# A change to a kernel

A Trainium2 kernel in raw Bass. Each change is traced through the code before it is run; then its result is given, and at the end why.

## The inputs

From the reference program:

~~~python
kernel_name = 'mk_metaformer_d2_conv_nhwc512_r4_d45907'
~~~

The reference program's inputs, by name, type and shape:

~~~text
x: float32 [8, 24, 24, 128]
L0_conv_wq_w: float32 [16, 128]
L0_conv_wq_b: float32 [16]
L0_conv_wk_w: float32 [16, 128]
L0_conv_wk_b: float32 [16]
L0_conv_wv_w: float32 [16, 128]
L0_conv_wv_b: float32 [16]
L0_conv_out_w: float32 [128, 16]
L0_conv_out_b: float32 [128]
L0_conv_w_bias_table: float32 [24, 24]
L0_ffn_router: float32 [128, 8]
L0_ffn_shared_gate: float32 [128, 64]
L0_ffn_shared_up: float32 [128, 64]
L0_ffn_shared_down: float32 [64, 128]
L0_ffn_W_gate: float32 [8, 128, 64]
L0_ffn_W_up: float32 [8, 128, 64]
L0_ffn_W_down: float32 [8, 64, 128]
L1_conv_Wq: float32 [128, 16]
L1_conv_Wk: float32 [128, 16]
L1_conv_Wv: float32 [128, 128]
L1_conv_gamma: float32 [1]
L1_ffn_switch_w: float32 [16, 128]
L1_ffn_switch_b: float32 [16]
L1_ffn_expert_w: float32 [16, 128, 128]
L1_ffn_expert_b: float32 [16, 128]
~~~

## The kernel

This version passes the check below. Parts that the changes do not touch are left out, as marked.

~~~python
from contextlib import ExitStack
import concourse.bass as bass
from concourse import mybir
F32 = mybir.dt.float32
F32R = mybir.dt.float32r
BF16 = mybir.dt.bfloat16
I32 = mybir.dt.int32
ALU = mybir.AluOpType
ACT = mybir.ActivationFunctionType
AX = mybir.AxisListType
B, S, C = 8, 24, 128
SS = S * S
N = B * SS
P = 128
NT = N // P
HID = 16
G96 = 4 * S
T96 = SS // G96
E2, H2 = 8, 64
NB2 = E2 // 2 + 1
E1 = 16
CAP = int(1.2 * N / E1)
SR = P
SLOTS = E1 * 3 * SR
GT = 9
CH = 3 * P
HALF = SS // 2
NB_SS = -(-SS // P)
EPS_C, EPS_T = 1e-6, 1e-5
K_ID, K_TRI, K_ONE, K_DIAG, K_SEL, K_SGN, K_PRI, K_EB = 0, 128, 256, 384, 480, 992, 994, 1026
K_N = K_EB + 16
K_COLS = K_N + NT
class Steps:
    def __init__(self, eng, sem):
        self.eng, self.sem, self.base, self.n = eng, sem, 0, 0
    def did(self, ins):
        ins.then_inc(self.sem, 1)
        self.n += 1
    def wait(self):
        self.eng.wait_ge(self.sem, self.base + self.n)
    def enter(self, i, per):
        self.start, self.per = self.base + self.n, per
        self.base, self.n = self.start + i * per, 0
    def leave(self, trips):
        assert self.n == self.per, (self.n, self.per)
        self.base, self.n = self.start + trips * self.per, 0
def metaformer_kernel(nc, A, out):
    ctx = ExitStack()
    with ctx:
        def sb(name, shape, dt=F32):
            return ctx.enter_context(nc.sbuf_tensor(name, shape, dt))
        early, early_sems = ExitStack(), []
        def sem(name):
            early_sems.append(early.enter_context(nc.semaphore(name)))
            return early_sems[-1]
        def sems(name, n=2):
            return [sem(f"{name}{j}") for j in range(n)]
        def late_sem(name):
            return ctx.enter_context(nc.semaphore(name))
        def late_sems(name, n=2):
            return [late_sem(f"{name}{j}") for j in range(n)]
        R = sb("R", [P, NT, C])
# ... lines 63 to 65 left out
        NG = NT // GT
# ... lines 67 to 75 left out
        psum = [ctx.enter_context(nc.psum_tensor(f"ps{j}", [P, 1024], F32)) for j in range(4)]
        bank = [psum[j // 2][:, (j % 2) * 512:(j % 2) * 512 + 512] for j in range(8)]
        slots = nc.dram_tensor("slots", [2 * SLOTS + N, C], F32, kind="Internal").ap()
        def norm_stats(d, src, n, p, rows, eps, var_ok, mean=0.5):
            for t in range(n):
                ins = nc.vector.bn_stats(st[p][:rows, t, :], src[:, t, :])
            norm_moments(d, ins, n, p, rows, eps, var_ok, mean)
        def norm_moments(d, ins, n, p, rows, eps, var_ok, mean=0.5):
            moments(d, ins, st[p][:rows, 0:n, :], sm[p], n, rows, eps, var_ok, mean)
# ... lines 85 to 99 left out
        NORM_STEPS = 7
        def norm_rstd(n, p, rows, rstd_ok):
            nc.gpsimd.tensor_tensor(rstd[p][:rows, :n], sm[p][:rows, 5, :n], neg_half[:rows, :n],
                                    ALU.pow).then_inc(rstd_ok, 1)
        def norm_apply(src, n, p, rows, xn_ok):
            for t in range(n):
                ins = nc.vector.tensor_scalar(xn[p][:rows, t, :], src[:, t, :], sm[p][:rows, 4, t:t + 1],
                                              rstd[p][:rows, t:t + 1], ALU.subtract, ALU.mult)
            ins.then_inc(xn_ok, 1)
# ... lines 109 to 125 left out
        W_QK, W_V = wcol, wcol + C
# ... lines 127 to 130 left out
        def lsb(name, shape, dt=F32):
            return local.enter_context(nc.sbuf_tensor(name, shape, dt))
# ... lines 133 to 135 left out
        xall = stage1.enter_context(nc.sbuf_tensor("xall", [G96, B * T96, C], F32))
        NB1 = B * T96
        st1 = stage1.enter_context(nc.sbuf_tensor("st1", [G96, NB1, 6], F32))
        sm1 = stage1.enter_context(nc.sbuf_tensor("sm1", [G96, 4, NB1], F32))
        rstd1 = stage1.enter_context(nc.sbuf_tensor("rstd1", [G96, NB1], F32))
        half1 = stage1.enter_context(nc.sbuf_tensor("half1", [G96, 2 * T96], F32))
        scaled = [stage1.enter_context(nc.sbuf_tensor(f"scaled{j}", [G96, T96 * 3 * HID], F32)) for j in range(2)]
        centre = stage1.enter_context(nc.sbuf_tensor("centre", [P, P], F32))
        wc = stage1.enter_context(nc.sbuf_tensor("wc", [C, 3 * HID], F32))
        xaT = [wide0[:, p * SS:(p + 1) * SS] for p in range(2)]
        KB = (4, 5, 6)
# ... lines 147 to 181 left out
                def add_bias(b):
                    pool.wait_ge(scl_ok, b + 1)
                    nc.gpsimd.tensor_tensor(kvq[:, b], scaled[b % 2][:].rearrange("p (t d) -> p t d", t=T96),
                                            bkvq[:].rearrange("p (t d) -> p t d", t=T96), ALU.add).then_inc(kvq_ok, 1)
# ... lines 186 to 217 left out
                def scale(b):
                    dve.wait_ge(rstd_ok, b // 2 + 1)
                    dve.wait_ge(kvq_ps, b + 1)
                    if b >= 2:
                        dve.wait_ge(kvq_ok, b - 1)
                    nc.vector.tensor_tensor(scaled[b % 2][:].rearrange("p (t d) -> p t d", t=T96),
                                            bank[KB[b % 3]][:G96, :T96 * 3 * HID].rearrange("p (t d) -> p t d", t=T96),
                                            rstd1[:, T96 * b:T96 * (b + 1)].unsqueeze(2).to_broadcast([G96, T96, 3 * HID]),
                                            ALU.mult).then_inc(scl_ok, 1)
# ... lines 227 to 240 left out
                def transposes1(b):
                    p = b % 2
                    pe.wait_ge(xa_in[b], 16)
                    if b >= 2:
                        pe.wait_ge(xaT_ok, b - 1)
                    for t in range(T96):
                        last = nc.tensor.transpose(
                            psum[p][:, (t // 3) * 512 + (t % 3) * G96:(t // 3) * 512 + (t % 3) * G96 + G96],
                            xall[:, T96 * b + t, :], ident[:G96, :G96])
                    last.then_inc(xaT_ps, 1)
                def project(b):
                    pe.wait_ge(xaT_ok, b + 1)
                    if b >= 3:
                        pe.wait_ge(scl_ok, b - 2)
                    o = bank[KB[b % 3]]
                    for t in range(T96):
                        last = nc.tensor.matmul(o[:G96, t * 3 * HID:(t + 1) * 3 * HID],
                                                xaT[b % 2][:, t * G96:(t + 1) * G96], wc[:],
                                                start=True, stop=True)
                    last.then_inc(kvq_ps, 1)
# ... lines 261 to 273 left out
                def copy1(b):
                    act.wait_ge(xaT_ps, b + 1)
                    if b >= 2:
                        act.wait_ge(kvq_ps, b - 1)
                    nc.scalar.activation(xaT[b % 2].rearrange("c (h n) -> c h n", h=2),
                                         psum[b % 2][:].rearrange("c (h n) -> c h n", h=2)[:, :, :HALF],
                                         ACT.Copy).then_inc(xaT_ok, 1)
# ... lines 281 to 286 left out
        TD = T96 * HID
# ... lines 288 to 297 left out
        TOK = (6, 7, 0, 1)
# ... lines 299 to 301 left out
        def btd(a):
            return a[:].rearrange("p b (t d) -> p b t d", t=T96)
        def half(a, h):
            return a[:, 4 * h:4 * h + 4].rearrange("p b (t d) -> p b t d", t=T96)
# ... lines 306 to 313 left out
                def stats3(n):
                    dve.wait_ge(tok_ok, n + 1)
                    for t in range(3 * n, 3 * n + 3):
                        ins = nc.vector.bn_stats(st[t // GT][:, t % GT, :], R[:, t, :])
                    if n % 3 == 2:
                        norm_moments(f, ins, GT, n // 3, P, EPS_T, var3, mean=-0.5 if n < 6 else 0.5)
# ... lines 320 to 387 left out
            def _(pool):
                nc.gpsimd.memset(ytok[:, :2 * SS], 1.0).then_inc(ones2, 1)
                for g in range(NG):
                    pool.wait_ge(var3, g + 1)
                    norm_rstd(GT, g, P, rs3)
                    if g < 2:
                        pool.wait_ge(rs3, g + 1)
                        nc.gpsimd.tensor_tensor(nmr3[g][:], sm[g][:, 4, :], rstd[g][:], ALU.mult).then_inc(nm3, 1)
# ... lines 396 to 441 left out
        BEFORE = 2
        var5, rs5, xn5, dve5, k0 = (late_sem(n) for n in "var5 rs5 xn5 dve5 k0".split())
        V = [sb(f"V{p}", [P, NB_SS, C + 1]) for p in range(2)]
        Q = [sb(f"Q{p}", [97, NB_SS * P], F32R) for p in range(3)]
        K = [sb(f"K{p}", [97, NB_SS * P], F32R) for p in range(3)]
# ... lines 447 to 460 left out
        CB = [0, 1, 4, 5, 6, 7]
        TB = 4
        TH = NT // 2
        EARLY = TH // TB
# ... lines 465 to 470 left out
        def wide(c):
            return c[:].unsqueeze(2).to_broadcast([P, TH, E2])
        def first_max(d, v, oh, tmp, m):
            pri = konst[:, K_PRI:K_PRI + E2].unsqueeze(1).to_broadcast([P, TH, E2])
            d.did(nc.vector.tensor_tensor(tmp[:], v, wide(m), ALU.is_equal))
            d.wait()
            d.did(nc.vector.tensor_tensor(tmp[:], tmp[:], pri, ALU.mult))
            d.wait()
            d.did(nc.vector.tensor_reduce(m[:], tmp[:], AX.X, ALU.max))
            d.wait()
            d.did(nc.vector.tensor_tensor(oh[:], tmp[:], wide(m), ALU.is_equal))
            d.wait()
# ... lines 483 to 495 left out
        def weigh(d, h):
            d.eng.wait_ge(ex3, h + 1)
            d.did(nc.vector.tensor_reduce(col[0][:], ex8[h], AX.X, ALU.add))
            d.wait()
            d.did(nc.vector.reciprocal(col[1][:], col[0][:]))
            d.did(nc.vector.tensor_tensor(w8[1][:], w8[0][:], ex8[h], ALU.mult))
            d.wait()
            nc.vector.tensor_tensor(weights[:, h * TH:(h + 1) * TH], w8[1][:], wide(col[1]),
                                    ALU.mult).then_inc(spl3, 1)
        with nc.Block() as block:
            @block.gpsimd
            def _(pool):
                nc.gpsimd.memset(wd[H2:P, NB2 - 1, :], 0.0).then_inc(wz3, 1)
                pool.wait_ge(wz3, 1)
                nc.gpsimd.memset(cT[:].bitcast(F32), 0.0).then_inc(cz3, 1)
            @block.vector
            def _(dve):
                def apply(g):
                    dve.wait_ge(rs3, g + 1)
                    dve.wait_ge(tr3, 3 * (g - 1))
                    for t in range(GT):
                        ins = nc.vector.tensor_scalar(xn[g % 2][:, t, :], R[:, GT * g + t, :], sm[g][:, 4, t:t + 1],
                                                      rstd[g][:, t:t + 1], ALU.subtract, ALU.mult)
                        if t % 3 == 2:
                            ins.then_inc(xn3[g % 2], 1)
                def low_halves3(g):
                    for u in range(3 * g, 3 * g + 3):
                        dve.wait_ge(xt3, u + 1)
                        at = slice(CH * u, CH * (u + 1))
                        nc.vector.tensor_tensor(xTL[:, at], bank[CB[u % 6]][:, :CH], xTH[:, at].bitcast(F32),
                                                ALU.subtract).then_inc(xl3, 1)
                def keep_logits(g):
                    u = 3 * g + 2
                    dve.wait_ge(lm3[u % 2], u // 2 + 1)
                    nc.vector.tensor_copy(lg2[:, GT * g:GT * (g + 1), :],
                                          bank[2 + g % 2][:, :GT * E2].rearrange("p (t e) -> p t e", e=E2)
                                          ).then_inc(lg3[g % 2], 1)
# ... lines 533 to 562 left out
                def logits(i, u):
                    q = u % 2
                    pe.wait_ge(xt3, 6 * i + u + 1)
                    if u % 3 == 0 and i:
                        pe.wait_ge(lg3[u // 3], i)
                    for t in range(3):
                        k = 3 * (u % 3) + t
                        last = nc.tensor.matmul(bank[2 + u // 3][:, k * E2:(k + 1) * E2], xTf[q][:, t * P:(t + 1) * P],
                                                rt2[:], start=True, stop=True)
                    last.then_inc(lm3[q], 1)
# ... lines 573 to 586 left out
            def _(dve):
                d = Steps(dve, dve3b)
                d.n = TOP2_STEPS
                choose(d, 1)
                weigh(d, 1)
                for b in range(NT // TB):
                    dve.wait_ge(cH3, b + 1)
                    at = slice(b * TB * P, (b + 1) * TB * P)
                    nc.vector.tensor_tensor(cT[32:32 + E2, at], bank[b % 8][:E2, :], cT[0:E2, at].bitcast(F32),
                                            ALU.subtract).then_inc(cL3, 1)
            @block.scalar
            def _(act):
                def high_weights(first, end):
                    for b in range(first, end):
                        act.wait_ge(cps3, b + 1)
                        nc.scalar.activation(cT[0:E2, b * TB * P:(b + 1) * TB * P], bank[b % 8][:E2, :],
                                             ACT.Copy).then_inc(cH3, 1)
                act.wait_ge(cz3, 1)
                high_weights(0, EARLY)
                act.wait_ge(sl3, 2)
                nc.scalar.activation(ex8[1], d8[1], ACT.Exp).then_inc(ex3, 1)
                high_weights(EARLY, NT // TB)
            @block.tensor
            def _(pe):
                for b in range(NT // TB):
                    if b == EARLY:
                        pe.wait_ge(spl3, 2)
                    if b >= 8:
                        pe.wait_ge(cL3, b - 7)
                    for t in range(TB):
                        last = nc.tensor.transpose(bank[b % 8][:E2, t * P:(t + 1) * P], weights[:, b * TB + t, :], ident)
                    last.then_inc(cps3, 1)
# ... lines 619 to 626 left out
        ZFILLS = SLOTS // (SR * 12) + NT // 12
        TRIPS = N // CH // 2
        UB = 2 * NB2
        UPT = 2 * (NB2 - 1)
        UPS = NB2 - 1
        def use(i, u):
            return u % 2, NB2 * i + u // 2
        def rows(k):
            return P if k < NB2 - 1 else H2
# ... lines 636 to 655 left out
            def _(sp):
                sp.wait_ge(z4, 1)
                for k in range(SLOTS // (SR * 12)):
                    sp.dma_start(slots[k * SR * 12:(k + 1) * SR * 12, :].rearrange("(p t) c -> p t c", t=12),
                                 zrow[:SR]).then_inc(zf4, 16)
                for k in range(NT // 12):
                    first = SLOTS + k * P * 12
                    sp.dma_start(slots[first:first + P * 12, :].rearrange("(p t) c -> p t c", t=12),
                                 zrow[:]).then_inc(zf4, 16)
                sp.wait_ge(zf4, 16 * ZFILLS)
            @block.tensor
            def _(pe):
                def tokens(i, u):
                    return bass.ds(CH * (2 * i + u // NB2), CH)
                def product3(o, w, at, emptied=None):
                    nc.tensor.matmul(o, gu_w[0][:, w], xTH[:, at], start=True, stop=False)
                    nc.tensor.matmul(o, gu_w[0][:, w], xTL[:, at], start=False, stop=False)
                    if emptied is not None:
                        pe.wait_ge(t_ok, emptied)
                    return nc.tensor.matmul(o, gu_w[1][:, w], xTH[:, at], start=False, stop=True)
                def feed(i, u):
                    q, n = use(i, u)
                    k = u % NB2
                    pe.wait_ge(s_ok[q], n)
                    if any(v % NB2 == NB2 - 1 for v in (u - 2, u + UB - 2)):
                        pe.wait_ge(h_ok[q], n)
                    emptied = UPT * i + (NB2 - 1) * (u // NB2) + k if k < NB2 - 1 else None
                    product3(bank[q][:, :CH], slice(2 * k * P, (2 * k + 1) * P), tokens(i, u), emptied
                             ).then_inc(g_ps[q], 1)
                    if k < NB2 - 1:
                        nc.tensor.matmul(bank[4][:, :CH], sel[:, k * P:(k + 1) * P], cT[:, tokens(i, u)],
                                         start=True, stop=True).then_inc(cb_ps, 1)
                        pe.wait_ge(h_ok[q], n)
                        product3(bank[2 + q][:, :CH], slice((2 * k + 1) * P, (2 * k + 2) * P),
                                 tokens(i, u)).then_inc(u_ps[q], 1)
                def down(i, u):
                    q, n = use(i, u)
                    k, p = u % NB2, u // NB2
                    if k == 0:
                        pe.wait_ge(yS[p], i)
                    pe.wait_ge(h_ok[q], n + 1)
                    nc.tensor.matmul(bank[5 + p][:, :CH], wd[:, k, :], h4[q][:],
                                     start=k == 0, stop=k == NB2 - 1).then_inc(dn[q], 1)
                def back(i, p):
                    pe.wait_ge(yS[p], i + 1)
                    if p == 0:
                        pe.wait_ge(R_ok, 2 * i)
                    else:
                        pe.wait_ge(R_ok, 2 * i + 1)
                    for t in range(3):
                        last = nc.tensor.transpose(bank[7][:, t * P:(t + 1) * P], y4[p][:, t * P:(t + 1) * P], ident)
                    last.then_inc(zt[p], 1)
                def trip(i, first, final):
                    for u in range(UB):
                        if u + 1 < UB:
                            feed(i, u + 1)
                        elif not final:
                            feed(i + 1, 0)
                        down(i, u)
                        if u == 1 and not first:
                            back(i - 1, 1)
                        if u == NB2 + 1:
                            back(i, 0)
                pe.wait_ge(wz3, 1)
                feed(0, 0)
                trip(0, True, False)
                with pe.Fori(1, TRIPS - 1) as i:
                    trip(i, False, False)
                trip(TRIPS - 1, False, True)
                back(TRIPS - 1, 1)
            @block.scalar
            def _(act):
                def silu(i, u):
                    q, n = use(i, u)
                    r = rows(u % NB2)
                    act.wait_ge(g_ps[q], n + 1)
                    act.wait_ge(h_ok[q], n)
                    nc.scalar.activation(s4[q][:r], bank[q][:r, :CH], ACT.Silu).then_inc(s_ok[q], 1)
                def trip(i, final):
                    for u in range(UB):
                        if u + 1 < UB:
                            silu(i, u + 1)
                        elif not final:
                            silu(i + 1, 0)
                        if u % NB2 == NB2 - 1:
                            p = u // NB2
                            q, n = use(i, u)
                            act.wait_ge(dn[q], n + 1)
                            act.wait_ge(zt[p], i)
                            nc.scalar.activation(y4[p][:], bank[5 + p][:, :CH], ACT.Copy).then_inc(yS[p], 1)
                silu(0, 0)
                trip(0, False)
                with act.Fori(1, TRIPS - 1) as i:
                    trip(i, False)
                trip(TRIPS - 1, True)
            @block.vector
            def _(dve):
                d = Steps(dve, t_ok)
                def residual(i, p):
                    dve.wait_ge(zt[p], i + 1)
                    at = bass.ds(6 * i + 3 * p, 3)
                    nc.vector.tensor_tensor(R[:, at, :], R[:, at, :], bank[7][:, :CH].rearrange("p (t c) -> p t c", c=C),
                                            ALU.add).then_inc(R_ok, 1)
                def trip(i, first, final):
                    for u in range(UB):
                        q, n = use(i, u)
                        k = u % NB2
                        r = rows(k)
                        dve.wait_ge(s_ok[q], n + 1)
                        if k < NB2 - 1:
                            dve.wait_ge(cb_ps, UPT * i + (NB2 - 1) * (u // NB2) + k + 1)
                            d.did(nc.vector.tensor_tensor(t4[q][:], bank[4][:, :CH], s4[q][:], ALU.mult))
                            d.wait()
                            dve.wait_ge(u_ps[q], UPS * i + sum(v % 2 == q and v % NB2 < NB2 - 1 for v in range(u + 1)))
                            dve.wait_ge(dn[q], n)
                            nc.vector.tensor_tensor(h4[q][:], bank[2 + q][:, :CH], t4[q][:],
                                                    ALU.mult).then_inc(h_ok[q], 1)
                        else:
                            dve.wait_ge(dn[q], n)
                            nc.vector.tensor_tensor(h4[q][:r], bank[q][r:2 * r, :CH], s4[q][:r],
                                                    ALU.mult).then_inc(h_ok[q], 1)
                        if u == 2 and not first:
                            residual(i - 1, 1)
                        if u == NB2 + 2:
                            residual(i, 0)
                        if final:
                            ahead(u)
                def ahead(u):
                    if u < 6:
                        g = u // 3
                        for t in range(3 * (u % 3), 3 * (u % 3) + 3):
                            ins = nc.vector.bn_stats(st[g][:, t, :], R[:, GT * g + t, :])
                        if u % 3 == 2:
                            norm_moments(f, ins, GT, g, P, EPS_C, var5)
                    elif u < 9:
                        if u == 6:
                            dve.wait_ge(rs5, 1)
                        for t in range(3 * (u - 6), 3 * (u - 6) + 3):
                            ins = nc.vector.tensor_scalar(xn[0][:, t, :], R[:, t, :], sm[0][:, 4, t:t + 1],
                                                          rstd[0][:, t:t + 1], ALU.subtract, ALU.mult)
                        if u == 8:
                            ins.then_inc(xn5, 1)
                f = Steps(dve, dve5)
                trip(0, True, False)
                with dve.Fori(1, TRIPS - 1) as i:
                    d.enter(i - 1, UPT)
                    trip(i, False, False)
                d.leave(TRIPS - 2)
                trip(TRIPS - 1, False, True)
                residual(TRIPS - 1, 1)
        local.close()
        GN = GT * P
        JB = [(k * P, min(P, SS - k * P)) for k in range(NB_SS)]
        PT = pt_tiles
        PT_AT = [0, P - SS % P]
        hT, lT = wide1, wide2
        gidx = sb("gidx", [P, NT], I32)
        prob = sb("prob", [P, NT])
        local = ExitStack()
        ctx.callback(local.close)
        sH = [lsb(f"sH{p}", [P, SS], F32R) for p in range(2)]
        sQK = [lsb(f"sQK{p}", [P, SS], F32R) for p in range(2)]
        rs = [lsb(f"rs{p}", [P, NB_SS]) for p in range(2)]
        nmr = [lsb(f"nmr{p}", [P, GT]) for p in range(2)]
        tri = lsb("tri", [P, P], BF16)
        ones = lsb("ones", [P, P], BF16)
        oh = [lsb(f"oh{p}", [P, GT, E1], BF16) for p in range(2)]
        lg = [lsb(f"lg{p}", [P, GT, E1]) for p in range(2)]
        lx = [lsb(f"lx{p}", [P, GT, E1]) for p in range(2)]
        w1 = [lsb(f"w1_{p}", [P, GT, E1]) for p in range(2)]
        cm = [lsb(f"cm{p}", [P, 8, GT]) for p in range(2)]
        sidx = [lsb(f"sidx{p}", [P, GT], I32) for p in range(2)]
        var6, rs6, xn6, t_ps, t_hi, t_lo, qk_ps, sh_ok, st_ok, qk_in = (
            late_sem(n) for n in "var6 rs6 xn6 t_ps t_hi t_lo qk_ps sh_ok st_ok qk_in".split())
        qk_in = [qk_in, late_sem("qk_in1")]
        no_max = late_sem("no_max")
        v_ps, v_ok, e_ps, mx_ok, mT, mH, mL, et_ps, pt_ok, pv, o_ok, k6 = (
            late_sem(n) for n in "v_ps v_ok e_ps mx_ok mT mH mL et_ps pt_ok pv o_ok k6".split())
        l_tr, l_xt, l_ps, lg_ok, d6, ex6, oh6, cnt6, cr6, sx6, rr5, r6 = (
            late_sem(n) for n in "l_tr l_xt l_ps lg_ok d6 ex6 oh6 cnt6 cr6 sx6 rr5 r6".split())
        sc6 = late_sems("sc6")
        early.close()
        NBANK = 4
        TR_AT, YE_AT, BIAS_AT = (2, 3), (4, 5), (4, 5, 2)
        ROUTED = NG - 1
        DENSE0 = GT * ROUTED
        LANES, UNIT_BANK = 3, (0, 1, 6, 7)
        NUNIT = GT * 4
        def lane_tile(lane, i):
            return DENSE0 + LANES * i + lane
        SUMS = [(lane_tile(lane, k // (E1 + 1)), (k % (E1 + 1) or None) and k % (E1 + 1) - 1)
                for _, lane, k in sorted((3 * k + 4 * lane, lane, k) for lane in range(LANES)
                                         for k in range(GT // LANES * (E1 + 1)))]
        def unit_of(tile, e):
            i, lane = divmod(tile - DENSE0, LANES)
            return LANES * (4 * i + e // 4) + lane
        def unit_tile(u):
            return lane_tile(u % LANES, u // LANES // 4), u // LANES % 4
        def last_sum(u):
            tile, quad = unit_tile(u)
            return SUMS.index((tile, 4 * quad + 3)) + 1
        SUMS_AHEAD, UNITS_AHEAD, UNIT_AT = 20, 7, (5, 9, 12)
        SUMS_EACH = [1 + (e % 4 == 3) for e in range(E1)]
        COMBINE_AT = [24 + 12 * j for j in range(ROUTED * 3 - 1)]
        SET_AT = [SUMS.index((lane_tile(LANES - 1, i), E1 - 1)) + 1 for i in range(GT // LANES)]
        NXE, NYE = 9, 6
        xe = [lsb(f"xe{e}", [SR, 3, C]) for e in range(NXE)]
        fetched = [xn[0][:], xn[1][:], wide0[:, GT * C:2 * GT * C].rearrange("p (t c) -> p t c", c=C)]
        xeT = [wide0[:, 2 * GT * C + q * CH:2 * GT * C + (q + 1) * CH] for q in range(NBANK)]
        spare = wide0[:SR, 2 * GT * C + NBANK * CH:]
        ye = [spare[:, e * CH:(e + 1) * CH].rearrange("p (t c) -> p t c", c=C) for e in range(NYE)]
        dense_w = lsb("dense_w", [P, GT, E1])
        drop_w = lsb("drop_w", [P, GT])
        wT = lsb("wT", [E1, GT * P])
        xTd = lsb("xTd", [P, GT * P])
        in7, st7 = late_sems("in7", E1), late_sems("st7", NYE)
        tr7, xt7, ym7, ye7 = (late_sem(n) for n in "tr7 xt7 ym7 ye7".split())
        dw9, wt9, wc9, q9, s9, b9 = (late_sem(n) for n in "dw9 wt9 wc9 q9 s9 b9".split())
        ga8 = late_sems("ga8", ROUTED * 3)
        r8, d8o, o8 = late_sem("r8"), late_sem("d8o"), late_sem("o8")
        rows_in = slots[0:SLOTS, :].rearrange("(e p t) c -> e p t c", e=E1, t=3)
        rows_out = slots[SLOTS + N:, :].rearrange("(e p t) c -> e p t c", e=E1, t=3)
        out_t = out.rearrange("b h w c -> (b h w) c").rearrange("(t p) c -> p t c", p=P)
        def halves(ap, rows=P):
            return ap[:rows].rearrange("r (h n) -> r h n", h=2)[:, :, :HALF]
        def i_blocks(n):
            g, odd = n // 2, n % 2
            if not odd:
                return [(k * P, m, GT * g + k, 0) for k, (_, m) in enumerate(JB)]
            return [(0, P // 2, GT * g + NB_SS - 1, P // 2)] + [
                ((k + 1) * P, P, GT * g + NB_SS + k, 0) for k in range(NB_SS - 1)]
        def tiles(g):
            return slice(GT * g, GT * (g + 1))
        def ahead(n):
            g, chunks = ((n + 3) // 2, (0, 1)) if n % 2 else ((n + 2) // 2, (2,))
            return (g, chunks) if 0 <= g < NG else (None, ())
        def behind(n, lag):
            g = (n - lag) // 2
            return g if (n - lag) % 2 == 0 and 0 <= g < NG else None
        def xn_buffer(g):
            return xn[g % 2] if g < NG - 1 else wide0[:, :GT * C].rearrange("p (t c) -> p t c", c=C)
        def l_bank(g, c):
            if c == 2:
                return (bank[0][:, CH:], bank[0][:, CH:], bank[5], bank[2])[g]
            return bank[(2 if g == 2 else 4) + c]
        PART = ((0, 4), (4, 8), (8, GT))
        ROUTED_IN = {B - 3: 0, B - 2: 1}
        def xT_part(c):
            return xTd[:, PART[c][0] * P:PART[c][1] * P]
        def logit_at(g):
            return l_bank(g, 0)[:, :GT * E1].rearrange("p (t e) -> p t e", e=E1)
        def e_pair(n, k):
            return 1 if n else 1 - k % 2
        def per_expert(c, n=GT):
            return c.unsqueeze(2).to_broadcast([P, n, E1])
        with nc.Block() as block:
            @block.gpsimd
            def _(pool):
                for g in range(BEFORE, NG):
                    p = g % 2
                    pool.wait_ge(var5, g + 1)
                    pool.wait_ge(xn5, g - 1)
                    norm_rstd(GT, p, P, rs5)
                    pool.wait_ge(rs5, g + 1)
                    pool.wait_ge(t_ps, 3 * (g - 1))
                    for t in range(GT):
                        ins = nc.gpsimd.tensor_scalar(xn[p][:, t, :], R[:, GT * g + t, :], sm[p][:, 4, t:t + 1],
                                                      rstd[p][:, t:t + 1], ALU.subtract, ALU.mult)
                    ins.then_inc(xn5, 1)
                def scatter(g, ts):
                    if ts[0] == 0:
                        pool.wait_ge(sx6, g + 1)
                    for t in ts:
                        nc.gpsimd.indirect_dma_start(
                            slots, bass.IndirectOffsetOnAxis(sidx[g % 2][:, t:t + 1], 0),
                            xn_buffer(g)[:, t, :], None).then_inc(sc6[g % 2], 16)
                def rstd6(g):
                    p = g % 2
                    pool.wait_ge(var6, g + 1)
                    norm_rstd(GT, p, P, rs6)
                    pool.wait_ge(rs6, 2 * g + 1)
                    nc.gpsimd.tensor_tensor(nmr[p][:], sm[p][:, 4, :], rstd[p][:], ALU.mult).then_inc(rs6, 1)
                rstd6(0)
                rstd6(1)
                scatter(0, range(GT))
                rstd6(2)
                scatter(1, range(GT))
                rstd6(3)
                scatter(2, range(GT))
                pool.wait_ge(pv, NB_SS * B)
                for j in range(NYE):
                    pool.wait_ge(st7[j], 16 * len(range(j, E1, NYE)))
                for t in range(GT * ROUTED):
                    nc.gpsimd.indirect_dma_start(
                        fetched[t // GT][:, t % GT, :], None, slots,
                        bass.IndirectOffsetOnAxis(gidx[:, t:t + 1], 0)).then_inc(ga8[t // 3], 16)
            @block.sync
            def _(sp):
                for done in early_sems:
                    sp.sem_clear(done)
                for n in range(B):
                    q = n % 3
                    sp.wait_ge(st_ok, n + 1)
                    if n >= 3:
                        sp.wait_ge(et_ps, NB_SS * (n - 2))
                    sp.dma_start(Q[q][0:64, :SS].bitcast(F32), sQK[n % 2][0:64, :].bitcast(F32)).then_inc(qk_in[n % 2], 16)
                    sp.dma_start(K[q][0:64, :SS].bitcast(F32), sQK[n % 2][64:128, :].bitcast(F32)).then_inc(
                        qk_in[n % 2], 16)
                    if n >= 3:
                        sp.dma_start(K[q][64:97, :SS].bitcast(F32), nomax[:]).then_inc(no_max, 16)
                sp.wait_ge(sc6[0], 16 * GT * 2)
                sp.wait_ge(sc6[1], 16 * GT)
                for e in range(E1):
                    if e >= NXE:
                        sp.wait_ge(tr7, e - NXE + 1)
                    sp.dma_start(xe[e % NXE][:], rows_in[e]).then_inc(in7[e], 16)
                def put_dense(i):
                    at = slice(lane_tile(0, i), lane_tile(0, i + 1))
                    sp.wait_ge(d8o, i + 1)
                    sp.dma_start(out_t[:, at, :], R[:, at, :]).then_inc(o8, 16)
                def put_part(part):
                    at = slice(3 * part, 3 * part + 3)
                    sp.wait_ge(r8, part + 1)
                    sp.dma_start(out_t[:, at, :], R[:, at, :]).then_inc(o8, 16)
                put_dense(0)
                for part in range(3):
                    put_part(part)
                put_dense(1)
                for part in range(3, ROUTED * 3 - 1):
                    put_part(part)
                put_dense(2)
                put_part(ROUTED * 3 - 1)
                sp.wait_ge(o8, 16 * (ROUTED * 3 + 3))
            @block.vector
            def _(dve):
                d = Steps(dve, dve5)
                o_step = Steps(dve, rr5)
                r = Steps(dve, r6)
                def apply5(g):
                    p = g % 2
                    dve.wait_ge(rs5, g + 1)
                    norm_apply(R[:, tiles(g), :], GT, p, P, xn5)
                def maximum(n, k):
                    m = JB[k][1]
                    dve.wait_ge(e_ps, NB_SS * n + k + 1)
                    if k == 0 and n >= 2:
                        dve.wait_ge(mT, n - 1)
                    nc.vector.tensor_reduce(mx[n % 2][:m, k:k + 1], halves(psum[e_pair(n, k)], m), AX.XY,
                                            ALU.max).then_inc(mx_ok, 1)
                def stack(n):
                    dve.wait_ge(sh_ok, n + 1)
                    if n >= 2:
                        dve.wait_ge(qk_in[n % 2], 32 * (n // 2))
                    nc.vector.scalar_tensor_tensor(
                        sQK[n % 2][:].rearrange("r (h n) -> r h n", h=2), halves(psum[2]), konst[:, K_SGN + 1:K_SGN + 2],
                        sH[n % 2][:].bitcast(F32).rearrange("r (h n) -> r h n", h=2),
                        ALU.mult, ALU.subtract).then_inc(st_ok, 1)
                def low_row(n):
                    dve.wait_ge(mH, n + 1)
                    nc.vector.tensor_tensor(K[n % 3][96:97, :SS], psum[1][0:1, :SS], K[n % 3][64:65, :SS].bitcast(F32),
                                            ALU.subtract).then_inc(mL, 1)
                def attended(n, ks):
                    blocks = i_blocks(n)
                    dve.wait_ge(pv, NB_SS * n + ks[-1] + 1)
                    for k in ks:
                        _, m, _, lo = blocks[k]
                        at = k % 3 * (C + 1) + C
                        o_step.did(nc.vector.reciprocal(rs[n % 2][lo:lo + m, k:k + 1],
                                                        bank[6 + k // 3][lo:lo + m, at:at + 1]))
                    o_step.wait()
                    for k in ks:
                        _, m, tile, lo = blocks[k]
                        o = bank[6 + k // 3][lo:lo + m, k % 3 * (C + 1):k % 3 * (C + 1) + C]
                        at = R[lo:lo + m, tile, :]
                        nc.vector.scalar_tensor_tensor(at, o, rs[n % 2][lo:lo + m, k:k + 1], at,
                                                       ALU.mult, ALU.add).then_inc(o_ok, 1)
                def low_halves(n):
                    g, chunks = ahead(n)
                    for c in chunks:
                        dve.wait_ge(t_hi, 3 * g + c + 1)
                        at = slice(g * GN + c * CH, g * GN + (c + 1) * CH)
                        nc.vector.tensor_tensor(lT[:, at], bank[4 + c % 2][:, :CH], hT[:, at].bitcast(F32),
                                                ALU.subtract).then_inc(t_lo, 1)
                def add_bias(g):
                    dve.wait_ge(l_ps, g + 1)
                    nc.vector.tensor_tensor(lg[g % 2][:], logit_at(g), rb1[:].unsqueeze(1).to_broadcast([P, GT, E1]),
                                            ALU.add).then_inc(lg_ok, 1)
                def route_max(g):
                    p = g % 2
                    c = cm[p]
                    dve.wait_ge(lg_ok, g + 1)
                    r.did(nc.vector.tensor_reduce(c[:, 0], lg[p][:], AX.X, ALU.max))
                    r.wait()
                    nc.vector.tensor_tensor(lx[p][:], lg[p][:], per_expert(c[:, 0]), ALU.subtract).then_inc(d6, 1)
                    r.did(nc.vector.tensor_tensor(w1[p][:], lg[p][:], per_expert(c[:, 0]), ALU.is_equal))
                def route_first(g):
                    p = g % 2
                    c = cm[p]
                    r.wait()
                    r.did(nc.vector.tensor_tensor(w1[p][:], w1[p][:],
                                                  konst[:, K_PRI + 16:K_PRI + 32].unsqueeze(1).to_broadcast([P, GT, E1]),
                                                  ALU.mult))
                    r.wait()
                    r.did(nc.vector.tensor_reduce(c[:, 1], w1[p][:], AX.X, ALU.max))
                    r.wait()
                    nc.vector.tensor_tensor(oh[p][:], w1[p][:], per_expert(c[:, 1]), ALU.is_equal).then_inc(oh6, 1)
                def route_slot(g):
                    p = g % 2
                    c = cm[p]
                    dve.wait_ge(oh6, g + 1)
                    r.did(nc.vector.tensor_tensor(w1[p][:], oh[p][:],
                                                  konst[:, K_EB:K_EB + E1].unsqueeze(1).to_broadcast([P, GT, E1]),
                                                  ALU.mult))
                    r.wait()
                    r.did(nc.vector.tensor_reduce(c[:, 2], w1[p][:], AX.X, ALU.add))
                def place_counts(g):
                    p = g % 2
                    dve.wait_ge(cnt6, g + 1)
                    if g:
                        dve.wait_ge(cr6, g)
                    r.did(nc.vector.tensor_tensor(lg[p][:], bank[4][:, :GT * E1].rearrange("p (t e) -> p t e", e=E1),
                                                  carry[:, p].unsqueeze(1).to_broadcast([P, GT, E1]), ALU.add))
                    nc.vector.tensor_tensor(carry[:, 1 - p], bank[4][:, GT * E1:(GT + 1) * E1], carry[:, p],
                                            ALU.add).then_inc(cr6, 1)
                def place_sums(g):
                    p = g % 2
                    c = cm[p]
                    r.wait()
                    r.did(nc.vector.tensor_tensor(w1[p][:], lg[p][:], oh[p][:], ALU.mult))
                    dve.wait_ge(ex6, g + 1)
                    r.did(nc.vector.tensor_reduce(c[:, 3], lx[p][:], AX.X, ALU.add))
                    r.wait()
                    r.did(nc.vector.tensor_reduce(c[:, 4], w1[p][:], AX.X, ALU.add))
                    r.did(nc.vector.reciprocal(prob[:, tiles(g)], c[:, 3]))
# ... lines 1090 to 1108 left out
                def weigh_dense():
                    p = ROUTED % 2
                    c = cm[p]
                    r.wait()
                    r.did(nc.vector.tensor_scalar(c[:, 5], c[:, 4], float(CAP), None, ALU.is_le))
                    r.wait()
                    r.did(nc.vector.tensor_tensor(c[:, 6], c[:, 5], prob[:, tiles(ROUTED)], ALU.mult))
                    r.wait()
                    nc.vector.tensor_tensor(dense_w[:], oh[p][:], per_expert(c[:, 6]), ALU.mult).then_inc(dw9, 1)
                    nc.vector.tensor_tensor(drop_w[:], prob[:, tiles(ROUTED)], c[:, 6], ALU.subtract).then_inc(dw9, 1)
# ... lines 1119 to 1206 left out
                def combine(part):
                    dve.wait_ge(ga8[part], 16 * 3)
                    for t in range(3 * part, 3 * part + 3):
                        ins = nc.vector.scalar_tensor_tensor(R[:, t, :], fetched[t // GT][:, t % GT, :], prob[:, t:t + 1],
                                                             R[:, t, :], ALU.mult, ALU.add)
                    ins.then_inc(r8, 1)
                count, latest = 0, {}
                def add_to(t, of, weight):
                    nonlocal count
                    if t in latest:
                        dve.wait_ge(s9, latest[t] + 1)
                    at = R[:, t, :]
                    nc.vector.scalar_tensor_tensor(at, of, weight, at, ALU.mult, ALU.add).then_inc(s9, 1)
                    latest[t] = count
                    count += 1
                def sums(first, end):
                    for tile, e in SUMS[first:end]:
                        w = tile - DENSE0
                        if e is None:
                            add_to(tile, xn_buffer(ROUTED)[:, w, :], drop_w[:, w:w + 1])
                            continue
                        u = unit_of(tile, e)
                        if e % 4 == 0:
                            dve.wait_ge(q9, u + 1)
                        add_to(tile, bank[UNIT_BANK[u % 4]][:, e % 4 * C:(e % 4 + 1) * C], dense_w[:, w, e:e + 1])
                def expert7(e):
                    dve.wait_ge(ym7, e + 1)
                    if e >= NYE:
                        dve.wait_ge(st7[e % NYE], 16 * (e // NYE))
                    nc.vector.tensor_tensor(ye[e % NYE], bank[YE_AT[e % 2]][:SR, :CH].rearrange("p (t c) -> p t c", c=C),
                                            eb[:SR, e:e + 1, :].to_broadcast([SR, 3, C]), ALU.add).then_inc(ye7, 1)
                def add_expert_bias(i):
                    dve.wait_ge(b9, i + 1)
                    dve.wait_ge(s9, count)
                    at = slice(lane_tile(0, i), lane_tile(0, i + 1))
                    nc.vector.tensor_tensor(R[:, at, :], R[:, at, :], bank[BIAS_AT[i]][:, :CH].rearrange("p (t c) -> p t c", c=C),
                                            ALU.add).then_inc(d8o, 1)
                dve.wait_ge(dw9, 2)
                sums(0, SUMS_AHEAD)
                for e in range(E1):
                    expert7(e)
                    sums(count, count + SUMS_EACH[e])
                behind7 = count
                for i in range(behind7, len(SUMS)):
# ... lines 1251 to 1258 left out
                def high_halves(n):
                    g, chunks = ahead(n)
                    for c in chunks:
                        act.wait_ge(t_ps, 3 * g + c + 1)
                        nc.scalar.activation(hT[:, g * GN + c * CH:g * GN + (c + 1) * CH], bank[4 + c % 2][:, :CH],
                                             ACT.Copy).then_inc(t_hi, 1)
                def router_copy(g, c):
                    act.wait_ge(l_tr, 3 * g + (3 if g < 2 else c + 1))
                    if g:
                        act.wait_ge(l_ps, g)
                    nc.scalar.activation(xT_part(c), l_bank(g, c)[:, :(PART[c][1] - PART[c][0]) * P],
                                         ACT.Copy).then_inc(l_xt, 1)
                def route_exp(g):
                    act.wait_ge(d6, g + 1)
                    nc.scalar.activation(lx[g % 2][:], lx[g % 2][:], ACT.Exp).then_inc(ex6, 1)
                def normalise(g, c):
                    for t in range(*PART[c]):
                        ins = nc.scalar.activation(xn_buffer(g)[:, t, :], R[:, GT * g + t, :], ACT.Identity,
                                                   bias=nmr[g % 2][:, t:t + 1], scale=rstd[g % 2][:, t:t + 1])
                    ins.then_inc(xn6, 1)
# ... lines 1279 to 1325 left out
                def store(e):
                    act.wait_ge(ye7, e + 1)
                    act.dma_start(rows_out[e], ye[e % NYE]).then_inc(st7[e % NYE], 16)
# ... lines 1329 to 1354 left out
            def _(pe):
                issued = dict(T=0, QK=0, V=0, L=0, C=0)
                def banks_empty():
                    for kind, read in (("T", t_lo), ("QK", st_ok), ("V", v_ok), ("L", lg_ok), ("C", cr6)):
                        if issued[kind]:
                            pe.wait_ge(read, issued[kind])
                def transposes(n):
                    g, chunks = ahead(n)
                    if chunks:
                        pe.wait_ge(xn5, g + 1)
                        banks_empty()
                    for c in chunks:
                        for t in range(3):
                            last = nc.tensor.transpose(bank[4 + c % 2][:, t * P:(t + 1) * P], xn[g % 2][:, 3 * c + t, :],
                                                       ident)
                        last.then_inc(t_ps, 1)
                        issued["T"] += 1
                def project_qk(n):
                    banks_empty()
                    w = slice(W_QK, W_QK + C)
                    for h in range(2):
                        o = psum[2][:, h * 512:h * 512 + HALF]
                        at = slice(n * SS + h * HALF, n * SS + (h + 1) * HALF)
                        nc.tensor.matmul(o, gu_w[0][:, w], hT[:, at], start=True, stop=False)
                        nc.tensor.matmul(o, gu_w[0][:, w], lT[:, at], start=False, stop=False)
                        last = nc.tensor.matmul(o, gu_w[1][:, w], hT[:, at], start=False, stop=True)
                    last.then_inc(qk_ps, 1)
                    issued["QK"] += 1
                def project_v(n):
                    banks_empty()
                    w = slice(W_V, W_V + C)
                    for k, (j0, m) in enumerate(JB):
                        o = psum[2][:m, k // 4 * 512 + k % 4 * C:k // 4 * 512 + k % 4 * C + C]
                        at = slice(n * SS + j0, n * SS + j0 + m)
                        nc.tensor.matmul(o, hT[:, at], gu_w[0][:, w], start=True, stop=False)
                        nc.tensor.matmul(o, lT[:, at], gu_w[0][:, w], start=False, stop=False)
                        last = nc.tensor.matmul(o, hT[:, at], gu_w[1][:, w], start=False, stop=True)
                    last.then_inc(v_ps, 1)
                    issued["V"] += 1
# ... lines 1394 to 1423 left out
                def maxima_row(n):
                    pe.wait_ge(mx_ok, NB_SS * (n + 1))
                    for k, (i0, _) in enumerate(JB):
                        last = nc.tensor.transpose(psum[1][:, i0:i0 + P], mx[n % 2][:, k:k + P], ident)
                    last.then_inc(mT, 1)
                def attend(n, k):
                    i0 = i_blocks(n)[k][0]
                    if k == 0:
                        pe.wait_ge(pt_ok, NB_SS * (n + 1))
                        pe.wait_ge(v_ok, n + 1)
                    if k in (0, 3) and n:
                        pe.wait_ge(o_ok, NB_SS * (n - 1) + (3 if k == 0 else NB_SS))
                    for jk in range(NB_SS):
                        last = nc.tensor.matmul(bank[6 + k // 3][:, k % 3 * (C + 1):(k % 3 + 1) * (C + 1)],
                                                PT[n % 2][:, jk, i0:i0 + P], V[n % 2][:, jk, :],
                                                start=jk == 0, stop=jk == NB_SS - 1)
                    last.then_inc(pv, 1)
                def router_transposes(g, c):
                    pe.wait_ge(xn6, 3 * g + c + 1)
                    for t in range(*PART[c]):
                        at = t - PART[c][0]
                        last = nc.tensor.transpose(l_bank(g, c)[:, at * P:(at + 1) * P], xn_buffer(g)[:, t, :], ident)
                    last.then_inc(l_tr, 1)
                    if c == 1:
                        issued["L"] += 1
                def logits(g):
                    pe.wait_ge(l_xt, 3 * g + 3)
                    for t in range(GT):
                        last = nc.tensor.matmul(l_bank(g, 0)[:, t * E1:(t + 1) * E1], xTd[:, t * P:(t + 1) * P], rt1[:],
                                                start=True, stop=True)
                    last.then_inc(l_ps, 1)
# ... lines 1455 to 1469 left out
                def dense(u):
                    if u >= len(UNIT_BANK):
                        pe.wait_ge(s9, last_sum(u - len(UNIT_BANK)))
                    tile, quad = unit_tile(u)
                    nc.tensor.matmul(bank[UNIT_BANK[u % 4]], xTd[:, (tile - DENSE0) * P:(tile - DENSE0 + 1) * P],
                                     ew[:, 4 * quad:4 * quad + 4, :].rearrange("c e f -> c (e f)"),
                                     start=True, stop=True).then_inc(q9, 1)
# ... lines 1477 to 1518 left out
                pe.wait_ge(o_ok, NB_SS * B)
                for u in range(UNITS_AHEAD):
                    dense(u)
                def product(e):
                    pe.wait_ge(xt7, e + 1)
                    if e >= 2:
                        pe.wait_ge(ye7, e - 1)
                    for t in range(3):
                        last = nc.tensor.matmul(bank[YE_AT[e % 2]][:SR, t * C:(t + 1) * C],
                                                xeT[e % NBANK][:, t * SR:(t + 1) * SR], ew[:, e, :], start=True, stop=True)
                    last.then_inc(ym7, 1)
                pe.wait_ge(cr6, 4)
                unit = UNITS_AHEAD
                for e in range(E1):
                    pe.wait_ge(in7[e], 16)
# ... lines 1534 to 1538 left out
                    if e >= 2:
                        product(e - 2)
                    if e in UNIT_AT:
                        dense(unit)
                        unit += 1
# ... lines 1544 to 1585 left out
def lay_out(inputs):
# ... lines 1587 to 1590 left out
    qk = [np.tile(g["L1_conv_Wq"], (1, 4)), np.tile(g["L1_conv_Wk"], (1, 4))]
    return {
# ... lines 1593 to 1595 left out
        "bkvq": np.tile(np.concatenate([g[f"L0_conv_w{n}_b"] for n in "kvq"]), T96)[None],
# ... lines 1597 to 1609 left out
def kernel(**inputs):
    import numpy as np
    import concourse.bacc as bacc
    from concourse.bass_utils import run_bass_kernel_spmd
    nc = bacc.Bacc("TRN2", target_bir_lowering=False, num_devices=1)
    arrays = {f"in_{n}": np.ascontiguousarray(a) for n, a in lay_out(inputs).items()}
    A = {n[3:]: nc.dram_tensor(n, a.shape, mybir.dt.from_np(a.dtype), kind="ExternalInput").ap()
         for n, a in arrays.items()}
    out = nc.dram_tensor("out", (B, S, S, C), F32, kind="ExternalOutput").ap()
    metaformer_kernel(nc, A, out)
    r = run_bass_kernel_spmd(nc, [arrays], core_ids=[0])
    return r.results[0]["out"]
~~~

## The check

Each version is built for the chip and then run in the instruction-level simulator with its race detector on. The run must end, and the outputs must be finite and agree with the reference within bounds. A version can fail by a data race, a semaphore race, a deadlock, NaN or inf, wrong values, a read of memory that it has not written, or a refusal by the build. The simulator fills memory that was never written with NaN and refuses most reads of bytes that still belong to an earlier tile.

## Change 1, to the kernel above

~~~diff
--- before.py
+++ after.py
@@ -854,8 +854,8 @@
         def last_sum(u):
             tile, quad = unit_tile(u)
             return SUMS.index((tile, 4 * quad + 3)) + 1
-        SUMS_AHEAD, UNITS_AHEAD, UNIT_AT = 20, 7, (5, 9, 12)
-        SUMS_EACH = [1 + (e % 4 == 3) for e in range(E1)]
+        SUMS_AHEAD, UNITS_AHEAD, UNIT_AT = 20, 7, ()
+        SUMS_EACH = [int(e < 12) for e in range(E1)]
         COMBINE_AT = [24 + 12 * j for j in range(ROUTED * 3 - 1)]
         SET_AT = [SUMS.index((lane_tile(LANES - 1, i), E1 - 1)) + 1 for i in range(GT // LANES)]
         NXE, NYE = 9, 6
~~~

### Trace

1. The diff has one hunk with two lines. `UNIT_AT` goes from `(5, 9, 12)` to `()`, which controls when PE issues `dense(unit)` in the expert loop (banks 0, 1, 6, 7; semaphore `q9`). `SUMS_EACH` goes from 1 or 2 per expert to 1 for e < 12 and 0 afterwards, which controls how many `add_to` calls (semaphore `s9`, tensor `R`) DVE makes after each `expert7(e)`.

2. Order of `SUMS`. The sort key is `3 * k + 4 * lane`, with k from 0 to 50. Lane 0 gives 0, 3, 6...; lane 1 gives 4, 7, 10...; lane 2 gives 8, 11, 14.... The residues mod 3 differ, so no ties occur. The sorted keys run 0, 3, 4, 6, 7, 8, 9, ..., so for a key x from 6 up (in the early range) the index is x - 3.

3. PE before the loop. `for u in range(UNITS_AHEAD): dense(u)` issues units 0 to 6. Units 4, 5 and 6 wait on `s9` for `last_sum(0)`, `last_sum(1)`, `last_sum(2)`. Unit 0 ends at k=4, lane 0, key 12, index 9, so the wait is 10. Unit 1 has key 16, wait 14. Unit 2 has key 20, wait 18. DVE runs `sums(0, SUMS_AHEAD)`, 20 sums, before any expert. Do these 20 need a unit beyond 6? Index 19 is key 22, lane 1, k=6, e=5. The units opened (e % 4 == 0) up to there are 0 to 5: unit 5 is lane 2, e=4, key 23, index 20, so in fact only 0 to 4 open. The prologue closes, with `q9` reaching 7.

4. DVE in the loop, new counts. `sums(count, count + SUMS_EACH[e])` gives index 20 at e=0, 21 at e=1, 24 at e=4, 28 at e=8, 31 at e=11, and nothing for e = 12 to 15. `count` ends at 32 instead of 40. `behind7 = count` follows this value, and the next loop starts there, so no sum is skipped or repeated by the printed lines.

5. Which units do indices 20 to 31 open? Index 20, key 23: lane 2, k=5, e=4, unit 5, needing `q9` of 6. Index 24, key 27: lane 0, k=9, e=8; `unit_of` gives 3 * 2 + 0 = 6, needing 7. Both are covered by the prologue. Index 28, key 31: lane 1, k = 27 / 3 = 9, e=8; `unit_of` gives 3 * (0 + 2) + 1 = 7. The line `if e % 4 == 0: dve.wait_ge(q9, u + 1)` then waits for `q9` of 8. This is met after `expert7(8)`.

6. As a cross-check, the old constants put index 28 at expert 7 (counts 21, 22, 23, 25, 26, 27, 28, 30) and unit 7 at PE step 5. Index 32, key 35, opens unit 8; it fell at expert 10, with unit 8 at step 9. Index 36 opens unit 9 at expert 13, with unit 9 at step 12. The arithmetic agrees with the old schedule.

7. Who supplies the eighth `q9` increment now? Only `dense` increments `q9` in the printed lines. In the PE loop, `if e in UNIT_AT: dense(unit)` is never true. `unit` therefore remains 7 through the loop, and `dense(7)` can only come from the elided tail after the sixteen experts. Its own wait, `last_sum(3)` = 22 (key 24, index 21), would be met easily; the position in PE's stream is what matters.

8. Can PE finish its loop while DVE is held? At step e PE runs `product(e - 2)`, with `pe.wait_ge(ye7, e - 1)` inside for that expert's number. DVE has completed `expert7(0)` to `expert7(8)`, so `ye7` stops at 9. `product(9)` needs 8 and `product(10)` needs 9; both pass. `product(11)`, at PE step 13, needs 10. The tenth increment comes from `expert7(9)`, which follows the held `sums(28, 29)` in DVE's program. PE waits for DVE and DVE waits for `dense(7)` behind PE's wait. The cycle has no dependence on timing.

9. Remaining places. Part of the PE loop body and its tail are left out; the printed `UNIT_AT` test is the visible place for in-loop units, and no printed line moves unit 7 earlier. Shapes, banks and SBUF sizes are unchanged. Bank reuse remains guarded by `last_sum` and `q9`, since those use indices and not the schedule. `combine` positions in the elided loop are not needed for the finding.

10. Weighing. No race or illegal operand appears ahead of the stall. The certain fault is index 28 requiring unit 7, while only seven units are issued before PE blocks on `ye7` of 10. The forecast is a deadlock on every schedule, with slight doubt from the elided PE lines.

Verdict before the run: it deadlocks (chance of passing: 4 in 100).

### Result

The version deadlocked.

~~~text
DeadlockException: Deadlock detected!
simulate(): machine quiescent with 17 timeline(s) still parked — deadlock:
  Core 0: DVE waits for PE, PE waits for DVE.
  The program has branches, so an instruction said to be still to come may never run.
  Core 0: DVE is stuck at I-3174 (EventSemaphore, just before kernel.py:1219): q9 (Sem188) is 7 and must be >= 8. PE I-5033 (Matmult, kernel.py:1474) would add 1, but comes 27 instructions after I-4999, where PE is stuck; 28 more instructions would add to it.
  Core 0: PE is stuck at I-4999 (Matmult, kernel.py:1527): ye7 (Sem192) is 9 and must be >= 10. DVE I-3178 (TensorTensor, kernel.py:1236) would add 1, but comes 3 instructions after I-3174, where DVE is stuck; 6 more instructions would add to it.
  Core 0: PL is stuck at I-2268 (EventSemaphore, just after kernel.py:929): st70 (Sem247) is 32 and must be >= 48. ACT I-3857 (DMACopy, kernel.py:1328) would add 16, but comes 9 instructions after I-3842, where ACT is stuck.
  Core 0: SP is stuck at I-2502 (DMACopy, kernel.py:975): d8o (Sem175) is 0 and must be >= 1. DVE I-3252 (TensorTensor, kernel.py:1242) would add 1, but comes 47 instructions after I-3174, where DVE is stuck; 2 more instructions would add to it.
  Core 0: ACT is stuck at I-3842 (DMACopy, kernel.py:1328): ye7 (Sem192) is 9 and must be >= 10. DVE I-3178 (TensorTensor, kernel.py:1236) would add 1, but comes 3 instructi
~~~

## Trying a fix

Steps 5, 7 and 8 found this fault. DVE needs `q9` >= 8 for index 28, while PE, whose `UNIT_AT` is empty, is held with `ye7` at 9, short of 10. A repair must end the in-loop sums at index 27, the last one before index 28, which opens unit 7.

~~~diff
--- before.py
+++ after.py
@@ -856,5 +856,5 @@
             return SUMS.index((tile, 4 * quad + 3)) + 1
         SUMS_AHEAD, UNITS_AHEAD, UNIT_AT = 20, 7, ()
-        SUMS_EACH = [int(e < 12) for e in range(E1)]
+        SUMS_EACH = [int(e < 8) for e in range(E1)]
         COMBINE_AT = [24 + 12 * j for j in range(ROUTED * 3 - 1)]
         SET_AT = [SUMS.index((lane_tile(LANES - 1, i), E1 - 1)) + 1 for i in range(GT // LANES)]
~~~

Experts 0 to 7 now add indices 20 to 27. These open only units 5 and 6, so `q9` of 7 suffices and `expert7` can run through expert 15. `behind7` becomes 28, and the later loop takes the other 125 sums. The risk is the left-out tail: it likely issues units from 7 on and places `combine` relative to `behind7`, as 24 is below even the original 40. A fixed count there could fail, but appears unlikely. Chance of passing: 89 in 100.

The patched version passed the check.

The run confirms that 20 to 27 need no further unit and that the left-out tail, at which the forecast guessed, accepts `behind7` of 28; the patched version was not run on a chip. The patch cures the cycle and keeps `UNIT_AT` empty. It gives up four of the twelve in-loop sums, which move behind `expert7(15)`. The "must" before the patch is too strict: index 28 may stay in the loop if PE can issue unit 7 without an increment that the held DVE still owes. `UNIT_AT = (5,)`, which was not run, would issue it at PE step 5, and unit 8 is first needed at index 32, past the in-loop sums of change 1.

## Why change 1 failed

Each engine runs its own stream in program order, so two waits whose increments each stand behind the other never end. The rule is in the code. Before the change, `UNIT_AT = (5, 9, 12)` supplied unit 7 at PE step 5, ahead of the sum that opens it. A chip would hang too, as the Trainium skill's page "Debugging Trainium Hangs" lists unsatisfiable semaphore waits as a cause; not run there.

The trace in hindsight. The forecast of the trace was right. Steps 5, 7 and 8 decided it, and they hold.

Step 7 rested on left-out lines for where `dense(7)` is issued, and step 9 left the unseen part of the PE loop open. The message settles both: the next `q9` increment lies 27 instructions past PE's stall, with 28 more after it, which matches units 8 to 35. Step 4's statement about the resume point rests on `behind7 = count` and the loop header; the body of that loop is not printed, but the patched version passed with a resume point of 28. The trace named no second fault, and none showed.

To carry over. When producer steps are moved out of a loop that exchanges semaphores with a consumer engine, find the first consumer item that needs an unissued step, and check that the producer can reach that step without an increment which the held consumer still owes.
